# Table-building phase: loops renumbered from one, with semaphores given a starting credit

A Trainium2 kernel in raw Bass, reviewed for correctness before it was run.

## The reference

~~~python
import numpy as np
import jax
import jax.numpy as jnp
def _softmax(x, axis=-1):
    return jax.nn.softmax(x, axis=axis)
def _gelu(x):
    return jax.nn.gelu(x, approximate=True)
def _silu(x):
    return jax.nn.silu(x)
def _sigmoid(x):
    return jax.nn.sigmoid(x)
def _layernorm(x, axis=-1, eps=1e-05):
    m = jnp.mean(x, axis=axis, keepdims=True)
    v = jnp.var(x, axis=axis, keepdims=True)
    return (x - m) / jnp.sqrt(v + eps)
def _scatter_add(tgt, idx, src, axis=0):
    return tgt.at[idx].add(src)
def _segment_sum(src, seg, n):
    return jax.ops.segment_sum(src, seg, n)
kernel_name = 'mk_gnn_resnorm_d2_gnn_r32_b62c65'
def setup_inputs(seed: int=0):
    np.random.seed(seed)
    _w = jnp.asarray
    def _rec_inputs():
        import jax
        import jax.numpy as jnp
        _gk = jax.random.key(seed)
        x = -0.0003713 + 1 * jax.random.normal(jax.random.fold_in(_gk, 1), (3125, 256), jnp.float32)
        src = jax.random.randint(jax.random.fold_in(_gk, 2), (50000,), 0, 3125, jnp.int32)
        dst = jax.random.randint(jax.random.fold_in(_gk, 3), (50000,), 0, 3125, jnp.int32)
        _o = jnp.argsort(dst, stable=True)
        src = src[_o]
        dst = dst[_o]
        edge_type_16 = jax.random.randint(jax.random.fold_in(_gk, 12), (50000,), 0, 16, jnp.int32)
        edge_type_5 = jax.random.randint(jax.random.fold_in(_gk, 13), (50000,), 0, 5, jnp.int32)
        edge_weight1 = jax.random.uniform(jax.random.fold_in(_gk, 14), (50000, 1), jnp.float32, 0.0, 1)
        node_type_3 = jax.random.randint(jax.random.fold_in(_gk, 15), (3125,), 0, 3, jnp.int32)
        return (x, src, dst, edge_type_16, edge_type_5, edge_weight1, node_type_3)
    x, src, dst, edge_type_16, edge_type_5, edge_weight1, node_type_3 = _rec_inputs()
    def _L0_gnn_setup():
        import jax, jax.numpy as jnp
        import numpy as np
        N_NTYPES, N_ETYPES, H, D = (3, 5, 8, 32)
        N, E, C = (50000, 9375, 256)
        def typed_linear(x, W, types, n_types):
            out = jnp.zeros((x.shape[0], W.shape[-1]), x.dtype)
            for t in range(n_types):
                out = out + jnp.where((types == t)[:, None], x @ W[t], 0.0)
            return out
        key = jax.random.key(seed)
        ks = jax.random.split(key, 13)
        s_c = 1.0 / np.sqrt(C)
        s_d = 1.0 / np.sqrt(D)
        return {'x': jax.random.normal(ks[0], (N, C), jnp.float32), 'Wk': jax.random.normal(ks[1], (N_NTYPES, C, C), jnp.float32) * s_c, 'Wq': jax.random.normal(ks[2], (N_NTYPES, C, C), jnp.float32) * s_c, 'Wv': jax.random.normal(ks[3], (N_NTYPES, C, C), jnp.float32) * s_c, 'Ratt': jax.random.normal(ks[4], (N_ETYPES, H, D, D), jnp.float32) * s_d, 'Rmsg': jax.random.normal(ks[5], (N_ETYPES, H, D, D), jnp.float32) * s_d, 'pri': jax.random.uniform(ks[6], (N_ETYPES, H), jnp.float32), 'Wa': jax.random.normal(ks[7], (N_NTYPES, C, C), jnp.float32) * s_c, 'skip': jax.random.normal(ks[8], (N_NTYPES,), jnp.float32), 'src': jax.random.randint(ks[9], (E,), 0, N), 'dst': jax.random.randint(ks[10], (E,), 0, N), 'etype': jax.random.randint(ks[11], (E,), 0, N_ETYPES), 'ntype': jax.random.randint(ks[12], (N,), 0, N_NTYPES)}
    _L0_gnn_all = _L0_gnn_setup()
    _L0_gnn_in = {k: v for k, v in _L0_gnn_all.items() if k in ('Wk', 'Wq', 'Wv', 'Ratt', 'Rmsg', 'pri', 'Wa', 'skip')}
    del _L0_gnn_all
    def _L1_gnn_setup():
        import jax, jax.numpy as jnp
        import numpy as np
        N_NODES = 50000
        N_EDGES = 25000
        NUM_RELS = 16
        FEAT = 256
        OUT = 256
        key = jax.random.key(seed)
        ks = jax.random.split(key, 7)
        h = jax.random.normal(ks[0], (N_NODES, FEAT), dtype=jnp.float32)
        norm = jax.random.uniform(ks[1], (N_EDGES, 1), dtype=jnp.float32)
        weight = jax.random.normal(ks[2], (NUM_RELS, FEAT, OUT), dtype=jnp.float32) * 0.05
        gate_weight = jax.random.normal(ks[3], (NUM_RELS, FEAT, 1), dtype=jnp.float32) * 0.05
        src = jax.random.randint(ks[4], (N_EDGES,), 0, N_NODES)
        dst = jax.random.randint(ks[5], (N_EDGES,), 0, N_NODES)
        rel_type = jax.random.randint(ks[6], (N_EDGES,), 0, NUM_RELS)
        return {'h': h, 'norm': norm, 'weight': weight, 'gate_weight': gate_weight, 'src': src, 'dst': dst, 'rel_type': rel_type}
    _L1_gnn_all = _L1_gnn_setup()
    _L1_gnn_in = {k: v for k, v in _L1_gnn_all.items() if k in ('weight', 'gate_weight')}
    del _L1_gnn_all
    return {'x': x, 'src': src, 'dst': dst, 'edge_type_16': edge_type_16, 'edge_type_5': edge_type_5, 'edge_weight1': edge_weight1, 'node_type_3': node_type_3, 'L0_gnn_Wk': _L0_gnn_in['Wk'], 'L0_gnn_Wq': _L0_gnn_in['Wq'], 'L0_gnn_Wv': _L0_gnn_in['Wv'], 'L0_gnn_Ratt': _L0_gnn_in['Ratt'], 'L0_gnn_Rmsg': _L0_gnn_in['Rmsg'], 'L0_gnn_pri': _L0_gnn_in['pri'], 'L0_gnn_Wa': _L0_gnn_in['Wa'], 'L0_gnn_skip': _L0_gnn_in['skip'], 'L1_gnn_weight': _L1_gnn_in['weight'], 'L1_gnn_gate_weight': _L1_gnn_in['gate_weight']}
def reference(x, src, dst, edge_type_16, edge_type_5, edge_weight1, node_type_3, L0_gnn_Wk, L0_gnn_Wq, L0_gnn_Wv, L0_gnn_Ratt, L0_gnn_Rmsg, L0_gnn_pri, L0_gnn_Wa, L0_gnn_skip, L1_gnn_weight, L1_gnn_gate_weight):
    import jax
    import jax.numpy as jnp
    def _L0_gnn_ref(x, Wk, Wq, Wv, Ratt, Rmsg, pri, Wa, skip, src, dst, etype, ntype):
        import jax, jax.numpy as jnp
        import numpy as np
        N_NTYPES, N_ETYPES, H, D = (3, 5, 8, 32)
        N, E, C = (50000, 9375, 256)
        def typed_linear(x, W, types, n_types):
            out = jnp.zeros((x.shape[0], W.shape[-1]), x.dtype)
            for t in range(n_types):
                out = out + jnp.where((types == t)[:, None], x @ W[t], 0.0)
            return out
        n = x.shape[0]
        k = typed_linear(x, Wk, ntype, N_NTYPES).reshape(n, H, D)
        q = typed_linear(x, Wq, ntype, N_NTYPES).reshape(n, H, D)
        v = typed_linear(x, Wv, ntype, N_NTYPES).reshape(n, H, D)
        k_e = k[src]
        v_e = v[src]
        q_e = q[dst]
        kw = jnp.zeros_like(k_e)
        mv = jnp.zeros_like(v_e)
        for r in range(N_ETYPES):
            m = (etype == r)[:, None, None]
            kw = kw + jnp.where(m, jnp.einsum('ehd,hdf->ehf', k_e, Ratt[r]), 0.0)
            mv = mv + jnp.where(m, jnp.einsum('ehd,hdf->ehf', v_e, Rmsg[r]), 0.0)
        a = (kw * q_e).sum(-1) * pri[etype] / jnp.sqrt(jnp.asarray(D, x.dtype))
        amax = jax.ops.segment_max(a, dst, num_segments=n)
        ex = jnp.exp(a - amax[dst])
        denom = jax.ops.segment_sum(ex, dst, num_segments=n)
        attn = ex / denom[dst]
        h = jax.ops.segment_sum(mv * attn[..., None], dst, num_segments=n)
        h = h.reshape(n, H * D)
        h = typed_linear(h, Wa, ntype, N_NTYPES)
        alpha = jax.nn.sigmoid(skip)[ntype][:, None]
        return h * alpha + x * (1.0 - alpha)
    def _L1_gnn_ref(h, norm, weight, gate_weight, src, dst, rel_type):
        import jax, jax.numpy as jnp
        import numpy as np
        N_NODES = 50000
        N_EDGES = 25000
        NUM_RELS = 16
        FEAT = 256
        OUT = 256
        n_nodes = h.shape[0]
        all_msg = jnp.einsum('nf,rfo->rno', h, weight)
        msg = all_msg[rel_type, src] * norm
        all_gate = jnp.einsum('nf,rf->rn', h, gate_weight[..., 0])
        gate = jax.nn.sigmoid(all_gate[rel_type, src])[:, None]
        msg = msg * gate
        agg = jax.ops.segment_sum(msg, dst, num_segments=n_nodes)
        return jax.nn.relu(agg)
    x = _layernorm(x + _L0_gnn_ref(x, L0_gnn_Wk, L0_gnn_Wq, L0_gnn_Wv, L0_gnn_Ratt, L0_gnn_Rmsg, L0_gnn_pri, L0_gnn_Wa, L0_gnn_skip, src, dst, edge_type_5, node_type_3), axis=-1)
    x = _layernorm(x + _L1_gnn_ref(x, edge_weight1, L1_gnn_weight, L1_gnn_gate_weight, src, dst, edge_type_16), axis=-1)
    return x
_drawn_inputs = setup_inputs
def setup_inputs(seed=0):
    import zlib
    import numpy as np
    out = dict(_drawn_inputs(seed))
    spreads = {}
    factors = {}
    for name, (base, spread) in spreads.items():
        noise = np.random.default_rng([zlib.crc32(name.encode()), seed]).standard_normal(out[name].shape)
        drawn = base * np.exp(spread * noise) if base else spread * noise
        out[name] = jnp.asarray(drawn.astype(out[name].dtype))
    for name, factor in factors.items():
        out[name] = (out[name] * factor).astype(out[name].dtype)
    return out
~~~

## The kernel before

This version passed the check below.

Parts that the change does not touch are left out, as marked.

~~~python
from contextlib import ExitStack
import concourse.bass as bass
from concourse import mybir
F32 = mybir.dt.float32
I32 = mybir.dt.int32
ALU = mybir.AluOpType
ACT = mybir.ActivationFunctionType
AX = mybir.AxisListType
P = 128
C = 256
HALVES = C // P
H, D = 8, 32
NT, ET, RT = 3, 5, 16
N, E = 3125, 50000
NODES = 112
ROUNDS = -(-N // NODES)
NPAD = ROUNDS * NODES
U = 16
G, GU = 4, 4
ROUND_EDGES = P * U
EPAD = E + ROUND_EDGES
COUNT_COLS = -(-E // P)
FAR = 1 << 20
BIG = 1e30
ROW = 2 * C + H
SUPER = 4
STEPS = ROUNDS // SUPER
EPS = 1e-5
CHUNKS = RT // 2
LAST = ROUNDS // 2 - 1
STAGES = 2
FIELDS = 6
class Round:
    def __init__(self, eng, i, par):
        self.eng, self.i, self.par = eng, i, par
        self.number = 2 * i + par
        self.done = 2 * i + (par + 1)
# ... lines 38 to 44 left out
    def last(self):
        return Round(self.eng, self.i, 0) if self.par else Round(self.eng, self.i - 1, 1)
    def next(self):
        return Round(self.eng, self.i, 1) if self.par == 0 else Round(self.eng, self.i + 1, 0)
def settle(eng, sem):
    eng.wait_ge(sem, 1)
def wait(eng, sem, value):
    if not (isinstance(value, int) and value <= 0):
        eng.wait_ge(sem, value)
def build(nc, x, nt_rows, rec, norm, dst_grid, Wk, Wq, Wv, Ratt, Rmsg, pri, Wa, skip, Wr, gate_w, out):
    ktab = nc.dram_tensor("kv_table", [NPAD * ET, 2 * C], F32).ap()
    qtab = nc.dram_tensor("query_table", [NPAD, C], F32).ap()
    x1tab = nc.dram_tensor("x1_table", [NPAD, C], F32).ap()
    mtab = nc.dram_tensor("message_table", [NPAD * RT, C], F32).ap()
    ktab_n = ktab.rearrange("(n r) c -> n (r c)", r=ET)
    mtab_n = mtab.rearrange("(n r) c -> n (r c)", r=RT)
    ctx = ExitStack()
    with ctx:
        def sb(name, shape, dt=F32):
            return ctx.enter_context(nc.sbuf_tensor(name, shape, dt))
        def sem(name):
            return ctx.enter_context(nc.semaphore(name))
# ... lines 67 to 76 left out
        SN = SUPER * NODES
        xmT = arena[:, a1:a1 + NT * HALVES * SN].rearrange("p (t h n) -> p t h n", t=NT, h=HALVES)
        a2 = a1 + NT * HALVES * SN
        kvT = arena[:, a2:a2 + 4 * SN].rearrange("p (k h n) -> p k h n", k=2, h=HALVES)
        assert a2 + 4 * SN <= 2 * U * ROW
        wr = sb("wr", [P, HALVES, RT, C])
        mstage = sb("mstage", [P, STAGES, RT // STAGES, C])
# ... lines 84 to 86 left out
        onehot = sb("onehot", [P, 2, U, NODES])
        xm = onehot[:, :, :, :].rearrange("p a b c -> p (a b c)")[:NODES, 0:NT * SUPER * C].rearrange(
            "p (t s c) -> p t s c", t=NT, s=SUPER)
        onehotT = sb("onehotT", [P, U, P])
        tstage = sb("tstage", [P, 2, ET, 2 * C])
        qstage = sb("qstage", [P, SUPER, C])
        recs = sb("recs", [P, ROUNDS, U, FIELDS], I32)
        norms = sb("norms", [P, ROUNDS, U])
# ... lines 95 to 122 left out
        S = sb("S", [P, H, U])
        masks = sb("masks", [P, 2, H, U])
        FB = sb("FB", [P, 2, H, U])
# ... lines 126 to 146 left out
        bank = [ctx.enter_context(nc.psum_tensor(f"bank{k}", [P, 512], F32)) for k in range(8)]
# ... lines 148 to 154 left out
        cnt_summed, starts_ready, meta_ready, mask_ready = (sem(n) for n in (
            "cnt_summed", "starts_ready", "meta_ready", "mask_ready"))
        xm_ready, xm_used, t_filled, t_act, t_dve = (sem(n) for n in (
            "xm_ready", "xm_used", "t_filled", "t_act", "t_dve"))
        t_stored, q_stored = sems("t_stored", 2), sems("q_stored", 2)
        q_loaded, x_loaded = sems("q_loaded", 2), sems("x_loaded", 2)
        idx_ready, oh_ready = sems("idx_ready", 2), sem("oh_ready")
# ... lines 162 to 188 left out
        JOBS = ([("xT", t, h) for t in range(NT) for h in range(HALVES)]
                + [("kvT", k, h) for k in range(2) for h in range(HALVES)]
                + [("q", s) for s in range(SUPER)]
                + [("tab", s, q) for s in range(SUPER) for q in range(5)])
        NJ = len(JOBS)
        def on_act(k):
            return JOBS[k][0] in ("xT", "q") or (JOBS[k][0] == "tab" and (JOBS[k][1] + JOBS[k][2]) % 2 == 0)
        A_IDX, D_IDX = {}, {}
        for k in range(NJ):
            d_ = A_IDX if on_act(k) else D_IDX
            d_[k] = len(d_) + 1
        NA, ND = len(A_IDX), len(D_IDX)
        def rounds(eng, body):
            for par in range(2):
                body(Round(eng, 0, par))
            with eng.Fori(1, LAST) as i:
                for par in range(2):
                    body(Round(eng, i, par))
            for par in range(2):
                body(Round(eng, LAST, par))
        def table_part(eng, s, job, b):
            _, t, q = job
            st = tstage[:NODES, t % 2, :, :]
            wait(eng, t_stored[t % 2], s * 32 + 16 * (t // 2))
            if q < 4:
                return st[:, 0:4, q * P:(q + 1) * P], b[:NODES, :].rearrange("p (r n) -> p r n", r=4)
            return st[:, 4, :], b[:NODES, :]
        @block.sync
        def _(sp):
            sp.dma_start(grid_i, dst_grid).then_inc(ld_grid, 16)
            sp.dma_start(x_all, x.rearrange("(j p) c -> p j c", p=NODES)).then_inc(ld_x, 16)
            for k, w in enumerate((Wk, Wv, Wq)):
                sp.dma_start(w_in[k], w.rearrange("t (h p) n -> p t h n", p=P)).then_inc(ld_w, 16)
            sp.wait_ge(zeroed, 1)
            for k, r in enumerate((Ratt, Rmsg)):
                for h in range(H):
                    q = D * (h % 4)
                    sp.dma_start(rel[q:q + D, k, h // 4, :, q:q + D],
                                 r[:, h].rearrange("r d f -> d r f")).then_inc(ld_rel, 16)
            for h in range(H):
                q = D * (h % 4)
                sp.dma_start(pris[q:q + D, h // 4, :], pri[h:h + 1, :].to_broadcast([D, ET])).then_inc(ld_rel, 16)
            sp.wait_ge(starts_ready, 1)
            with sp.Fori(0, ROUNDS) as j:
                s = sp.value_load(starts[0:1, bass.ds(j, 1)], min_val=0, max_val=E)
                sp.dma_start(recs[:, bass.ds(j, 1), :, :].rearrange("p j u f -> p (j u f)"),
                             rec[bass.ds(s, ROUND_EDGES), :].rearrange("(p u) f -> p (u f)", p=P)).then_inc(ld_rec, 16)
                sp.dma_start(norms[:, bass.ds(j, 1), :].rearrange("p j u -> p (j u)"),
                             norm[bass.ds(s, ROUND_EDGES)].rearrange("(p u) -> p u", p=P)).then_inc(ld_rec, 16)
            with sp.Fori(0, STEPS) as s:
                for t in range(SUPER):
                    ks = [JOBS.index(("tab", t, q)) for q in range(5)]
                    sp.wait_ge(t_act, s * NA + max(A_IDX[k] for k in ks if k in A_IDX))
                    sp.dma_start(qtab[bass.ds(s * SN + t * NODES, NODES), :], qstage[:NODES, t, :]).then_inc(q_stored[t % 2], 16)
                    sp.wait_ge(t_dve, s * ND + max(D_IDX[k] for k in ks if k in D_IDX))
                    sp.dma_start(ktab_n[bass.ds(s * SN + t * NODES, NODES), :],
                                 tstage[:NODES, t % 2, :, :].rearrange("p r c -> p (r c)")).then_inc(t_stored[t % 2], 16)
            for k in range(2):
                sp.wait_ge(q_stored[k], 16 * ROUNDS // 2)
            def load(r):
                wait(sp, qe_used[U // 2 - 1], r.before)
                sp.dma_start(qb[:NODES, r.par, :], qtab[bass.ds(r.number * NODES, NODES), :]).then_inc(q_loaded[r.par], 16)
                wait(sp, xs_ready, r.before)
                sp.dma_start(xb[:NODES, r.par, :], x[bass.ds(r.number * NODES, NODES), :]).then_inc(x_loaded[r.par], 16)
            def store(f):
                sp.wait_ge(x1_ready, f.done)
                sp.dma_start(x1tab[bass.ds(f.number * NODES, NODES), :], x1[:NODES, f.par, :]).then_inc(x1_stored, 16)
                for b in range(STAGES):
                    sp.wait_ge(m_evac[(b + 1) * CHUNKS // STAGES - 1], f.done)
                    w = RT // STAGES * C
                    sp.dma_start(mtab_n[bass.ds(f.number * NODES, NODES), b * w:(b + 1) * w],
                                 mstage[:NODES, b, :, :].rearrange("p r c -> p (r c)")).then_inc(m_stored[b], 16)
            def l0(r):
                if not r.final:
                    load(r.next())
                if not r.first:
                    store(r.last())
            load(Round(sp, 0, 0))
            rounds(sp, l0)
            store(Round(sp, LAST, 1))
            sp.wait_ge(x1_stored, 16 * ROUNDS)
            def l1(r):
                wait(sp, l_z, r.before)
                sp.dma_start(xb[:NODES, r.par, :], x1tab[bass.ds(r.number * NODES, NODES), :]).then_inc(l_x[r.par], 16)
                if not r.first:
                    last(r.last())
            def last(f):
                sp.wait_ge(l_y, f.done)
                sp.dma_start(out[bass.ds(f.number * NODES, NODES), :], x1[:NODES, f.par, :]).then_inc(l_out, 16)
            rounds(sp, l1)
            last(Round(sp, LAST, 1))
            sp.wait_ge(l_out, 16 * ROUNDS)
        @block.gpsimd
        def _(pool):
            pool.memset(mstage[:, :, :, :], 0.0).then_inc(zeroed, 1)
            pool.memset(ident[:, :], 0.0).then_inc(pool_step, 1)
            pool.memset(ones[:, :], 1.0)
            pool.memset(eps[:, :], EPS)
            pool.memset(carry[:, 0, 0:1], -BIG)
            pool.memset(carry[:, 1, P:P + 1], -BIG)
            pool.memset(cell[:, :, :, :], 0.0).then_inc(pool_step, 1)
            pool.iota(iota_n[:, :], pattern=[[1, NODES]], base=0, channel_multiplier=0,
                      allow_small_or_imprecise_dtypes=True)
            pool.iota(base[:, :], pattern=[[NODES, ROUNDS]], base=0, channel_multiplier=0,
                      allow_small_or_imprecise_dtypes=True)
            pool.wait_ge(pool_step, 2)
            pool.memset(cell[:, 0, :, 0:1], 2 * BIG)
            pool.memset(cell[:, 1, :, U - 1:U], 2 * BIG)
            pool.affine_select(out=ident[:, :], in_=ident[:, :], compare_op=ALU.not_equal, fill=1.0,
                               base=0, pattern=[[-1, P]], channel_multiplier=1).then_inc(const_ready, 1)
            pool.dma_start(nt_i[:NODES, :], nt_rows).then_inc(ld_small, 16)
            pool.dma_start(skips[:, :], skip.rearrange("(a t) -> a t", a=1).to_broadcast([P, NT])).then_inc(ld_small, 16)
            pool.dma_start(gw[:, :, :], gate_w.rearrange("(h p) r -> p h r", p=P)).then_inc(ld_wr, 16)
            pool.dma_start(wa[:, :, :, :], Wa.rearrange("t (h p) n -> p t h n", p=P)).then_inc(ld_wr, 16)
            for h in range(HALVES):
                pool.dma_start(wr[:, h, :, :], Wr[:, h * P:(h + 1) * P, :].rearrange("r p n -> p r n")).then_inc(ld_wr, 16)
            for k in range(2):
                pool.wait_ge(t_stored[k], 16 * ROUNDS // 2)
            def gather(pair, table, width, indices, landed):
                for par in range(2):
                    settle(pool, const_ready)
                    pool.wait_ge(indices[par], pair)
                    for u in range(U):
                        pool.indirect_dma_start(kv[:, par, u, 0:width], None, table,
                                                bass.IndirectOffsetOnAxis(ap=idx[:, par, u:u + 1], axis=0)
                                                ).then_inc(landed[par][u // GU], 16)
            with pool.Fori(1, ROUNDS // 2 + 1) as pair:
                gather(pair, ktab, 2 * C, idx_ready, kv_landed)
            for b in range(STAGES):
                pool.wait_ge(m_stored[b], 16 * ROUNDS)
            pool.wait_ge(agg_done, ROUNDS)
            with pool.Fori(1, ROUNDS // 2 + 1) as pair:
                gather(pair, mtab, C, l_idx, l_landed)
        @block.tensor
        def _(pe):
            mm = nc.tensor.matmul
            pe.wait_ge(const_ready, 1)
            pe.wait_ge(counted, ROUNDS)
            mm(bank[0][0:1, 0:ROUNDS], ones[:, :], cnt[:, :], start=True, stop=True).then_inc(cnt_summed, 1)
            pe.wait_ge(starts_ready, 1)
            pe.wait_ge(ld_w, 48)
            pe.wait_ge(rel_ready, 2)
            with pe.Fori(0, STEPS) as s:
                wait(pe, t_act, s * NA)
                wait(pe, t_dve, s * ND)
                wait(pe, xm_ready, s + 1)
                for k, job in enumerate(JOBS):
                    b = bank[k % 8]
                    if k >= 8:
                        if on_act(k - 8):
                            pe.wait_ge(t_act, s * NA + A_IDX[k - 8])
                        else:
                            pe.wait_ge(t_dve, s * ND + D_IDX[k - 8])
                    if job[0] == "xT":
                        _, t, h = job
                        for q in range(SUPER):
                            last = nc.tensor.transpose(b[:, q * NODES:(q + 1) * NODES],
                                                       xm[:, t, q, h * P:(h + 1) * P], ident[:NODES, :NODES])
                    elif job[0] == "kvT":
                        _, kk, ho = job
                        if (kk, ho) == (0, 0):
                            pe.wait_ge(t_act, s * NA + 6)
                        for n, (t, h) in enumerate((t, h) for t in range(NT) for h in range(HALVES)):
                            last = mm(b[:, 0:SN], w_in[kk][:, t, h, ho * P:(ho + 1) * P], xmT[:, t, h, :],
                                      start=(n == 0), stop=(n == 2 * NT - 1))
                            if (kk, ho, n) == (0, 0, 0):
                                last.then_inc(xm_used, 1)
                    elif job[0] == "q":
                        for n, (t, h) in enumerate((t, h) for t in range(NT) for h in range(HALVES)):
                            c = job[1] * NODES
                            last = mm(b[:NODES, 0:C], xmT[:, t, h, c:c + NODES], w_in[2][:, t, h, :],
                                      start=(n == 0), stop=(n == 2 * NT - 1))
                    else:
                        _, t, q = job
                        c = t * NODES
                        if (t, q) == (0, 0):
                            pe.wait_ge(t_dve, s * ND + 4)
                        if q < 4:
                            kk, h = q // 2, q % 2
                            last = mm(b[:NODES, 0:4 * P], kvT[:, kk, h, c:c + NODES], rel[:, kk, h, 0:4, :],
                                      start=True, stop=True)
                        else:
                            for kk in range(2):
                                for h in range(2):
                                    o = (2 * kk + h) * P
                                    last = mm(b[:NODES, o:o + P], kvT[:, kk, h, c:c + NODES], rel[:, kk, h, 4, :],
                                              start=True, stop=True)
                    last.then_inc(t_filled, 1)
            wait(pe, t_act, STEPS * NA)
            wait(pe, t_dve, STEPS * ND)
            pe.wait_ge(ld_wr, 64)
            def turn_onehot(r, g):
                if g == 0:
                    pe.wait_ge(oh_ready, r.done)
                if g:
                    pe.wait_ge(ohT_ready[g - 1], r.done)
                else:
                    wait(pe, ohT_ready[G - 1], r.number)
                for q in range(GU):
                    last = nc.tensor.transpose(b_ohT[:NODES, q * P:(q + 1) * P],
                                               onehot[:, r.par, g * GU + q, :], ident[:, :])
                last.then_inc(ohT_filled[g], 1)
            def hand_queries(r, g):
                if g == 0:
                    pe.wait_ge(q_loaded[r.par], r.loads(1))
                pe.wait_ge(ohT_ready[g], r.done)
                for pr in range(2 * g, 2 * g + 2):
                    if pr >= 2:
                        pe.wait_ge(qe_used[pr - 2], r.done)
                    else:
                        wait(pe, qe_used[U // 2 - 2 + pr], r.number)
                    for q in range(2):
                        last = mm(b_qe[pr % 2][:, q * C:(q + 1) * C], onehotT[:NODES, 2 * pr + q, :],
                                  qb[:NODES, r.par, :], start=True, stop=True)
                    last.then_inc(qe_ready[pr], 1)
            def turn_h(f):
                pe.wait_ge(hm_ready, f.done)
                for h in range(HALVES):
                    wait(pe, m_evac[CHUNKS - 2 + h], f.number)
                    for t in range(NT):
                        last = nc.tensor.transpose(b_m[h][:, t * NODES:(t + 1) * NODES],
# ... lines 410 to 448 left out
            def aggregate(r, g):
                pe.wait_ge(weighted[g], r.done)
                if g == 0:
                    wait(pe, hN_ready, r.number)
                for u in range(g * GU, g * GU + GU):
                    last = mm(b_agg[:NODES, 0:C + H], onehot[:, r.par, u, :], kv[:, r.par, u, C:ROW],
# ... lines 455 to 489 left out
            rounds(pe, l0)
            f = Round(pe, LAST, 1)
            turn_h(f)
            project(f)
            turn_x1(f)
            gates(f)
            for c in range(CHUNKS):
                message(f, c)
            def l1(r):
                wait(pe, l_z, r.before)
                pe.wait_ge(l_oh, r.done)
                for u in range(U):
                    if u % GU == 0:
                        pe.wait_ge(l_landed[r.par][u // GU], r.loads(GU))
                    last = mm(bank[r.par][:NODES, 0:C], onehot[:, r.par, u, :], kv[:, r.par, u, 0:C],
                              start=(u == 0), stop=(u == U - 1))
                last.then_inc(l_agg, 1)
            wait(pe, qe_used[U // 2 - 1], ROUNDS)
            rounds(pe, l1)
        @block.scalar
        def _(act):
            a = nc.scalar.activation
            act.wait_ge(ld_small, 32)
            a(alpha[:, :], skips[:, :], ACT.Exp, scale=-1.0).then_inc(alpha_exp, 1)
            with act.Fori(0, STEPS) as s:
                for k, job in enumerate(JOBS):
                    if not on_act(k):
                        continue
                    act.wait_ge(t_filled, s * NJ + (k + 1))
                    b = bank[k % 8]
                    if job[0] == "xT":
                        o, i = xmT[:, job[1], job[2], :], b[:, 0:SN]
                    elif job[0] == "q":
                        t = job[1]
                        wait(act, q_stored[t % 2], s * 32)
                        o, i = qstage[:NODES, t, :], b[:NODES, 0:C]
                    else:
                        o, i = table_part(act, s, job, b)
                    a(o, i, ACT.Copy).then_inc(t_act, 1)
            def spread_masks(r):
                wait(act, backT, r.number)
                j = bass.ds(r.number, 1)
                a(masks[:, :, :, :], edge_mask[:, j, :, :].rearrange("p j k u -> p (j k) u").unsqueeze(2)
                  .broadcast_to([P, 2, H, U]), ACT.Copy)
                a(gsum[:, :, :], ends[:, j, :].rearrange("p j k -> p (j k)").unsqueeze(2)
                  .broadcast_to([P, 2, H]), ACT.Copy).then_inc(masks_ready, 1)
            def keep_onehotT(r, g):
                act.wait_ge(ohT_filled[g], r.done)
                a(onehotT[:NODES, g * GU:(g + 1) * GU, :], b_ohT[:NODES, :].rearrange("p (a b) -> p a b", a=GU),
                  ACT.Copy).then_inc(ohT_ready[g], 1)
            def keep_hT(f):
                for h in range(HALVES):
                    act.wait_ge(hT_filled[h], f.done)
                    a(hmT[:, h, :, :], b_m[h][:, 0:NT * NODES].rearrange("p (t n) -> p t n", t=NT),
                      ACT.Copy).then_inc(hT_ready[h], 1)
            def residual(f):
                act.wait_ge(x_loaded[f.par], f.loads(1))
                wait(act, z_ready, f.number)
                a(xs[:NODES, :], xb[:NODES, f.par, :], ACT.Copy,
                  scale=keep[:NODES, bass.ds(f.number, 1)]).then_inc(xs_ready, 1)
            def deviation(f):
                act.wait_ge(mv_ready, f.done)
                a(sd[:NODES, :], mv[:NODES, 1:2], ACT.Sqrt, bias=eps[:NODES, :]).then_inc(sd_ready, 1)
            def keep_x1T(f):
                act.wait_ge(x1T_filled, f.done)
                a(x1T[:, :, :], b_tmp[:, 0:C - 2 * (P - NODES)].rearrange("p (h n) -> p h n", h=HALVES),
                  ACT.Copy).then_inc(x1T_ready, 1)
                act.wait_ge(gate_psum, f.done)
                a(eg[:NODES, :], b_out[:NODES, C:C + RT], ACT.Exp, scale=-1.0).then_inc(eg_ready, 1)
            def keep_message(f, c):
                b = c * STAGES // CHUNKS
                if c == 0:
                    act.wait_ge(gate_ready, f.done)
                if c % (CHUNKS // STAGES) == 0:
                    wait(act, m_stored[b], f.stores_before())
                act.wait_ge(m_filled[c], f.done)
                for k in range(2):
                    q = 2 * c + k
# ... lines 568 to 570 left out
            def keep_carry(r):
                act.wait_ge(carryT, r.done)
                a(carry_in[:, :, :], b_tmp[:H, :].rearrange("p (k n) -> p k n", k=4), ACT.Copy).then_inc(carry_copied, 1)
            def exps(r):
                act.wait_ge(d_ready, r.done)
                a(kv[:, r.par, :, 2 * C:ROW], dd[:, :, :].rearrange("p h u -> p u h"), ACT.Exp).then_inc(ex_ready, 1)
            act.wait_ge(meta_ready, 1)
            act.wait_ge(mask_ready, 1)
            def prepare(r):
                keep_onehotT(r, 0)
                keep_onehotT(r, 1)
            def l0(r):
# ... lines 583 to 595 left out
                exps(r)
                if not r.final:
                    prepare(r.next())
                if f:
                    for c in range(2, CHUNKS):
                        keep_message(f, c)
            prepare(Round(act, 0, 0))
            rounds(act, l0)
            f = Round(act, LAST, 1)
            keep_hT(f)
            residual(f)
            deviation(f)
            keep_x1T(f)
            for c in range(CHUNKS):
                keep_message(f, c)
            def l1(f):
                act.wait_ge(l_mv, f.done)
                a(sd[:NODES, :], mv[:NODES, 1:2], ACT.Sqrt, bias=eps[:NODES, :]).then_inc(l_sd, 1)
            rounds(act, l1)
        @block.vector
        def _(dve):
            v = nc.vector
            dve.wait_ge(ld_grid, 16)
            v.tensor_copy(grid_f, grid_i).then_inc(grid_ready, 1)
            dve.wait_ge(grid_ready, 1)
            for j in range(ROUNDS):
                v.tensor_scalar(grid_o, grid_f, float(j * NODES), None, ALU.is_lt, ALU.add,
                                accum_out=cnt[:, j:j + 1]).then_inc(counted, 1)
                dve.wait_ge(counted, j + 1)
            dve.wait_ge(cnt_summed, 1)
            v.tensor_copy(starts[:, :], bank[0][0:1, 0:ROUNDS]).then_inc(starts_ready, 1)
            step = [0]
            def link(ins):
                step[0] += 1
                ins.then_inc(meta_step, 1)
                dve.wait_ge(meta_step, step[0])
            dve.wait_ge(ld_small, 32)
            dve.wait_ge(alpha_exp, 1)
            for t in range(NT):
                link(v.tensor_scalar(nmask[:NODES, :, t], nt_i[:NODES, :], float(t), None, ALU.is_equal))
            link(v.tensor_scalar_add(alpha[:, :], alpha[:, :], 1.0))
            link(v.reciprocal(alpha[:, :], alpha[:, :]))
            for t in range(NT):
                link(v.tensor_scalar(calpha[:NODES, :, t], nmask[:NODES, :, t], alpha[:NODES, t:t + 1], None, ALU.mult))
            link(v.tensor_reduce(keep[:NODES, :], calpha[:NODES, :, :], AX.X, ALU.add))
            v.tensor_scalar(keep[:NODES, :], keep[:NODES, :], -1.0, 2.0, ALU.mult, ALU.add).then_inc(mask_ready, 1)
            dve.wait_ge(ld_rel, 24 * 16)
            for h in range(HALVES):
                v.scalar_tensor_tensor(rel[:, 0, h, :, :], rel[:, 0, h, :, :], float(D) ** -0.5,
                                       pris[:, h, :].unsqueeze(2).broadcast_to([P, ET, P]),
                                       ALU.mult, ALU.mult).then_inc(rel_ready, 1)
            dve.wait_ge(ld_x, 16)
            with dve.Fori(0, STEPS) as s:
                wait(dve, xm_used, s)
                for t in range(NT):
                    for q in range(SUPER):
                        j = bass.ds(s * SUPER + q, 1)
                        last = v.tensor_scalar(xm[:, t, q, :], x_all[:, j, :].rearrange("p j c -> p (j c)"),
                                               nmask[:NODES, j, t], None, ALU.mult)
                last.then_inc(xm_ready, 1)
                for k, job in enumerate(JOBS):
                    if on_act(k):
                        continue
                    dve.wait_ge(t_filled, s * NJ + (k + 1))
                    b = bank[k % 8]
                    if job[0] == "kvT":
                        o, i = kvT[:, job[1], job[2], :], b[:, 0:SN]
                    else:
                        o, i = table_part(dve, s, job, b)
                    v.tensor_copy(o, i).then_inc(t_dve, 1)
            dve.wait_ge(ld_rec, 32 * ROUNDS)
            dve.wait_ge(const_ready, 1)
            field = lambda k: recs[:, :, :, k]
            link(v.tensor_tensor(dstl[:, :, :], field(3), base[:, :].unsqueeze(2).broadcast_to([P, ROUNDS, U]), ALU.subtract))
            for k in range(2):
                link(v.tensor_tensor(same[:, :, k, :], field(3), field(4 + k), ALU.is_equal))
                link(v.tensor_scalar(same[:, :, k, :], same[:, :, k, :], -1.0, BIG, ALU.add, ALU.mult))
            link(v.tensor_copy(edge_mask[:, :, :, :], same[:, :, :, :]))
            link(v.memset(edge_mask[:, :, 0, 0:1], -BIG))
            link(v.memset(edge_mask[:, :, 1, U - 1:U], -BIG))
            for k in range(2):
                tmp = [cgrid[:, q * ROUNDS * U:(q + 1) * ROUNDS * U] for q in range(2)]
                link(v.tensor_copy(tmp[0].rearrange("p (j u) -> p j u", u=U), same[:, :, k, :]))
                c = cell[:, k, :, :].rearrange("p j u -> p (j u)")
                if k == 0:
                    link(v.tensor_tensor_scan(tmp[1], c, tmp[0], 0.0, ALU.add, ALU.min))
                else:
                    link(v.tensor_tensor_scan(tmp[1][:, ::-1], c[:, ::-1], tmp[0][:, ::-1], 0.0, ALU.add, ALU.min))
                link(v.tensor_copy(reach[:, :, k, :], tmp[1].rearrange("p (j u) -> p j u", u=U)))
            link(v.tensor_copy(ends[:, :, 0], reach[:, :, 0, U - 1]))
            v.tensor_copy(ends[:, :, 1], reach[:, :, 1, 0]).then_inc(meta_ready, 1)
            dve.wait_ge(meta_ready, 1)
            dve.wait_ge(t_filled, STEPS * NJ)
            def row_index(r, fields, types, signal):
                j = bass.ds(r.number, 1)
                f = lambda k: recs[:, j, :, k].rearrange("p j u -> p (j u)")
                v.scalar_tensor_tensor(idx[:, r.par, :], f(0), float(types), f(fields), ALU.mult, ALU.add).then_inc(signal[r.par], 1)
            def make_onehot(r, signal):
                d = dstl[:, bass.ds(r.number, 1), :].rearrange("p j u -> p (j u)").unsqueeze(2).broadcast_to([P, U, NODES])
                v.tensor_tensor(onehot[:, r.par, :, :], iota_n[:, :].unsqueeze(1).broadcast_to([P, U, NODES]), d,
                                ALU.is_equal).then_inc(signal, 1)
            def score(r, g):
                dve.wait_ge(kv_landed[r.par][g], r.loads(GU))
                for pr in range(2 * g, 2 * g + 2):
                    dve.wait_ge(qe_ready[pr], r.done)
                    k = kv[:, r.par, 2 * pr:2 * pr + 2, 0:C]
                    ins = v.tensor_tensor(k, k, b_qe[pr % 2][:, :].rearrange("p (a c) -> p a c", a=2), ALU.mult)
                    ins.then_inc(qe_used[pr], 1)
                dve.wait_ge(qe_used[2 * g], r.done)
                dve.wait_ge(qe_used[2 * g + 1], r.done)
                for u in range(g * GU, g * GU + GU, 4):
                    v.tensor_reduce(S[:, :, u:u + 4].rearrange("p h u -> p u h"),
                                    kv[:, r.par, u:u + 4, 0:C].rearrange("p u (h d) -> p u h d", h=H),
                                    AX.X, ALU.add).then_inc(scored[g], 1)
            def normalise(f):
# ... lines 711 to 718 left out
                dve.wait_ge(hN_ready, f.done)
                wait(dve, hT_filled[HALVES - 1], f.number)
                for t in range(NT):
                    last = v.tensor_scalar(hm[:NODES, t, :], hN[:NODES, :], calpha[:NODES, bass.ds(f.number, 1), t],
                                           None, ALU.mult)
                last.then_inc(hm_ready, 1)
# ... lines 725 to 733 left out
            def norm_rows(f):
                dve.wait_ge(sd_ready, f.done)
                v.reciprocal(rstd[:NODES, :], sd[:NODES, :]).then_inc(rstd_ready, 1)
                dve.wait_ge(rstd_ready, f.done)
                wait(dve, x1_stored, f.stores_before())
                v.tensor_scalar(x1[:NODES, f.par, :], z[:NODES, :], mv[:NODES, 0:1], rstd[:NODES, 0:1],
                                ALU.subtract, ALU.mult).then_inc(x1_ready, 1)
            def make_gates(f):
                dve.wait_ge(eg_ready, f.done)
                v.tensor_scalar_add(eg1[:NODES, :], eg[:NODES, :], 1.0).then_inc(eg1_ready, 1)
                dve.wait_ge(eg1_ready, f.done)
                wait(dve, m_evac[CHUNKS - 1], f.number)
                v.reciprocal(gate[:NODES, :], eg1[:NODES, :]).then_inc(gate_ready, 1)
            def softmax(r):
# ... lines 748 to 754 left out
            def softmax_carry(r):
# ... lines 756 to 760 left out
                pn = b_out[:, C + RT:C + RT + 2 * H].rearrange("p (k h) -> p k h", k=2).unsqueeze(3).broadcast_to([P, 2, H, U])
                re = reach[:, bass.ds(r.number, 1), :, :].rearrange("p j k u -> p (j k) u").unsqueeze(2).broadcast_to([P, 2, H, U])
                v.tensor_tensor(m2[:, :, :, :], pn, re, ALU.add).then_inc(m_a, 1)
                dve.wait_ge(m_a, r.done)
# ... lines 765 to 776 left out
            def l0(r):
# ... lines 778 to 793 left out
                softmax_carry(r)
                wait(dve, agg_done, r.number)
                if not r.final:
                    make_onehot(r.next(), oh_ready)
# ... lines 798 to 807 left out
            def finish(f):
                wait(dve, l_y, f.number)
                dve.wait_ge(l_agg, f.done)
                dve.wait_ge(l_x[f.par], f.loads(1))
# ... lines 812 to 820 left out
                dve.wait_ge(l_rstd, f.done)
                wait(dve, l_out, f.stores_before())
                v.tensor_scalar(x1[:NODES, f.par, :], z[:NODES, :], mv[:NODES, 0:1], rstd[:NODES, 0:1],
                                ALU.subtract, ALU.mult).then_inc(l_y, 1)
            def l1(r):
                wait(dve, l_agg, r.before)
                make_onehot(r, l_oh0)
                dve.wait_ge(l_oh0, r.done)
                w = norms[:, bass.ds(r.number, 1), :].rearrange("p j u -> p (j u)").unsqueeze(2).broadcast_to([P, U, NODES])
                o = onehot[:, r.par, :, :]
                v.tensor_tensor(o, o, w, ALU.mult).then_inc(l_oh, 1)
# ... lines 832 to 836 left out
            row_index(Round(dve, 0, 1), 2, RT, l_idx)
            wait(dve, x1_stored, 16 * ROUNDS)
            rounds(dve, l1)
            finish(Round(dve, LAST, 1))
def kernel(**inputs):
    import numpy as np
    import concourse.bacc as bacc
    from concourse.bass_utils import run_bass_kernel_spmd
    given = {k: np.asarray(v) for k, v in inputs.items()}
# ... lines 846 to 872 left out
    for name, a in arrays.items():
        sent[f"in_{name}"] = np.ascontiguousarray(a)
        args[name] = nc.dram_tensor(f"in_{name}", a.shape, mybir.dt.from_np(a.dtype), kind="ExternalInput").ap()
    out = nc.dram_tensor("out", (NPAD, C), F32, kind="ExternalOutput").ap()
# ... lines 877 to 880 left out
~~~

## The change

The table-building phase runs seven super-steps over SP, PE, ACT and DVE, and its first trip used to wait on semaphores for zero. The change counts the steps from 1 to STEPS and gives each recycling semaphore one step's worth of increments at the top of its owning engine's program. Every wait in the phase then has a positive target and becomes a plain `wait_ge`. Row offsets and the waits that close the phase are shifted by one step to match.

~~~diff
--- before.py
+++ after.py
@@ -208,14 +208,17 @@
                 body(Round(eng, LAST, par))
         def table_part(eng, s, job, b):
             _, t, q = job
             st = tstage[:NODES, t % 2, :, :]
-            wait(eng, t_stored[t % 2], s * 32 + 16 * (t // 2))
+            eng.wait_ge(t_stored[t % 2], s * 32 + 16 * (t // 2))
             if q < 4:
                 return st[:, 0:4, q * P:(q + 1) * P], b[:NODES, :].rearrange("p (r n) -> p r n", r=4)
             return st[:, 4, :], b[:NODES, :]
         @block.sync
         def _(sp):
+            for k in range(2):
+                sp.sem_inc(t_stored[k], 32)
+                sp.sem_inc(q_stored[k], 32)
             sp.dma_start(grid_i, dst_grid).then_inc(ld_grid, 16)
             sp.dma_start(x_all, x.rearrange("(j p) c -> p j c", p=NODES)).then_inc(ld_x, 16)
             for k, w in enumerate((Wk, Wv, Wq)):
                 sp.dma_start(w_in[k], w.rearrange("t (h p) n -> p t h n", p=P)).then_inc(ld_w, 16)
@@ -234,18 +237,18 @@
                 sp.dma_start(recs[:, bass.ds(j, 1), :, :].rearrange("p j u f -> p (j u f)"),
                              rec[bass.ds(s, ROUND_EDGES), :].rearrange("(p u) f -> p (u f)", p=P)).then_inc(ld_rec, 16)
                 sp.dma_start(norms[:, bass.ds(j, 1), :].rearrange("p j u -> p (j u)"),
                              norm[bass.ds(s, ROUND_EDGES)].rearrange("(p u) -> p u", p=P)).then_inc(ld_rec, 16)
-            with sp.Fori(0, STEPS) as s:
+            with sp.Fori(1, STEPS + 1) as s:
                 for t in range(SUPER):
                     ks = [JOBS.index(("tab", t, q)) for q in range(5)]
                     sp.wait_ge(t_act, s * NA + max(A_IDX[k] for k in ks if k in A_IDX))
-                    sp.dma_start(qtab[bass.ds(s * SN + t * NODES, NODES), :], qstage[:NODES, t, :]).then_inc(q_stored[t % 2], 16)
+                    sp.dma_start(qtab[bass.ds(s * SN + (t - SUPER) * NODES, NODES), :], qstage[:NODES, t, :]).then_inc(q_stored[t % 2], 16)
                     sp.wait_ge(t_dve, s * ND + max(D_IDX[k] for k in ks if k in D_IDX))
-                    sp.dma_start(ktab_n[bass.ds(s * SN + t * NODES, NODES), :],
+                    sp.dma_start(ktab_n[bass.ds(s * SN + (t - SUPER) * NODES, NODES), :],
                                  tstage[:NODES, t % 2, :, :].rearrange("p r c -> p (r c)")).then_inc(t_stored[t % 2], 16)
             for k in range(2):
-                sp.wait_ge(q_stored[k], 16 * ROUNDS // 2)
+                sp.wait_ge(q_stored[k], 16 * (ROUNDS // 2 + 2))
             def load(r):
                 wait(sp, qe_used[U // 2 - 1], r.before)
                 sp.dma_start(qb[:NODES, r.par, :], qtab[bass.ds(r.number * NODES, NODES), :]).then_inc(q_loaded[r.par], 16)
                 wait(sp, xs_ready, r.before)
@@ -302,9 +305,9 @@
             pool.dma_start(wa[:, :, :, :], Wa.rearrange("t (h p) n -> p t h n", p=P)).then_inc(ld_wr, 16)
             for h in range(HALVES):
                 pool.dma_start(wr[:, h, :, :], Wr[:, h * P:(h + 1) * P, :].rearrange("r p n -> p r n")).then_inc(ld_wr, 16)
             for k in range(2):
-                pool.wait_ge(t_stored[k], 16 * ROUNDS // 2)
+                pool.wait_ge(t_stored[k], 16 * (ROUNDS // 2 + 2))
             def gather(pair, table, width, indices, landed):
                 for par in range(2):
                     settle(pool, const_ready)
                     pool.wait_ge(indices[par], pair)
@@ -321,18 +324,20 @@
                 gather(pair, mtab, C, l_idx, l_landed)
         @block.tensor
         def _(pe):
             mm = nc.tensor.matmul
+            pe.sem_inc(t_filled, NJ)
+            pe.sem_inc(xm_used, 1)
             pe.wait_ge(const_ready, 1)
             pe.wait_ge(counted, ROUNDS)
             mm(bank[0][0:1, 0:ROUNDS], ones[:, :], cnt[:, :], start=True, stop=True).then_inc(cnt_summed, 1)
             pe.wait_ge(starts_ready, 1)
             pe.wait_ge(ld_w, 48)
             pe.wait_ge(rel_ready, 2)
-            with pe.Fori(0, STEPS) as s:
-                wait(pe, t_act, s * NA)
-                wait(pe, t_dve, s * ND)
-                wait(pe, xm_ready, s + 1)
+            with pe.Fori(1, STEPS + 1) as s:
+                pe.wait_ge(t_act, s * NA)
+                pe.wait_ge(t_dve, s * ND)
+                pe.wait_ge(xm_ready, s)
                 for k, job in enumerate(JOBS):
                     b = bank[k % 8]
                     if k >= 8:
                         if on_act(k - 8):
@@ -373,10 +378,10 @@
                                     o = (2 * kk + h) * P
                                     last = mm(b[:NODES, o:o + P], kvT[:, kk, h, c:c + NODES], rel[:, kk, h, 4, :],
                                               start=True, stop=True)
                     last.then_inc(t_filled, 1)
-            wait(pe, t_act, STEPS * NA)
-            wait(pe, t_dve, STEPS * ND)
+            pe.wait_ge(t_act, (STEPS + 1) * NA)
+            pe.wait_ge(t_dve, (STEPS + 1) * ND)
             pe.wait_ge(ld_wr, 64)
             def turn_onehot(r, g):
                 if g == 0:
                     pe.wait_ge(oh_ready, r.done)
@@ -508,11 +513,12 @@
             rounds(pe, l1)
         @block.scalar
         def _(act):
             a = nc.scalar.activation
+            act.sem_inc(t_act, NA)
             act.wait_ge(ld_small, 32)
             a(alpha[:, :], skips[:, :], ACT.Exp, scale=-1.0).then_inc(alpha_exp, 1)
-            with act.Fori(0, STEPS) as s:
+            with act.Fori(1, STEPS + 1) as s:
                 for k, job in enumerate(JOBS):
                     if not on_act(k):
                         continue
                     act.wait_ge(t_filled, s * NJ + (k + 1))
@@ -520,9 +526,9 @@
                     if job[0] == "xT":
                         o, i = xmT[:, job[1], job[2], :], b[:, 0:SN]
                     elif job[0] == "q":
                         t = job[1]
-                        wait(act, q_stored[t % 2], s * 32)
+                        act.wait_ge(q_stored[t % 2], s * 32)
                         o, i = qstage[:NODES, t, :], b[:NODES, 0:C]
                     else:
                         o, i = table_part(act, s, job, b)
                     a(o, i, ACT.Copy).then_inc(t_act, 1)
@@ -614,8 +620,9 @@
             rounds(act, l1)
         @block.vector
         def _(dve):
             v = nc.vector
+            dve.sem_inc(t_dve, ND)
             dve.wait_ge(ld_grid, 16)
             v.tensor_copy(grid_f, grid_i).then_inc(grid_ready, 1)
             dve.wait_ge(grid_ready, 1)
             for j in range(ROUNDS):
@@ -644,13 +651,13 @@
                 v.scalar_tensor_tensor(rel[:, 0, h, :, :], rel[:, 0, h, :, :], float(D) ** -0.5,
                                        pris[:, h, :].unsqueeze(2).broadcast_to([P, ET, P]),
                                        ALU.mult, ALU.mult).then_inc(rel_ready, 1)
             dve.wait_ge(ld_x, 16)
-            with dve.Fori(0, STEPS) as s:
-                wait(dve, xm_used, s)
+            with dve.Fori(1, STEPS + 1) as s:
+                dve.wait_ge(xm_used, s)
                 for t in range(NT):
                     for q in range(SUPER):
-                        j = bass.ds(s * SUPER + q, 1)
+                        j = bass.ds(s * SUPER + (q - SUPER), 1)
                         last = v.tensor_scalar(xm[:, t, q, :], x_all[:, j, :].rearrange("p j c -> p (j c)"),
                                                nmask[:NODES, j, t], None, ALU.mult)
                 last.then_inc(xm_ready, 1)
                 for k, job in enumerate(JOBS):
@@ -684,9 +691,9 @@
                 link(v.tensor_copy(reach[:, :, k, :], tmp[1].rearrange("p (j u) -> p j u", u=U)))
             link(v.tensor_copy(ends[:, :, 0], reach[:, :, 0, U - 1]))
             v.tensor_copy(ends[:, :, 1], reach[:, :, 1, 0]).then_inc(meta_ready, 1)
             dve.wait_ge(meta_ready, 1)
-            dve.wait_ge(t_filled, STEPS * NJ)
+            dve.wait_ge(t_filled, (STEPS + 1) * NJ)
             def row_index(r, fields, types, signal):
                 j = bass.ds(r.number, 1)
                 f = lambda k: recs[:, j, :, k].rearrange("p j u -> p (j u)")
                 v.scalar_tensor_tensor(idx[:, r.par, :], f(0), float(types), f(fields), ALU.mult, ALU.add).then_inc(signal[r.par], 1)
~~~

## The check

The check is the build for the chip, then a run in the instruction-level simulator with its race detector on. The run must end, and the outputs must be finite and agree with the reference within bounds. The ways it can end:

A. it passes
B. a data race: two accesses to the same memory (SBUF, PSUM or DRAM) that nothing orders, a PSUM bank conflict among them
C. a semaphore race: a wait that different increments can meet, or an increment or clear that is not ordered with a wait and can change what the wait sees
D. deadlock or hang: instructions wait on each other for ever, whether the build finds the cycle, the simulator stops, or the run times out
E. NaN or inf turns up in an output or on the way
F. wrong values: finite, but they differ from the reference by more than the check allows
G. a read of memory that was never written or still holds another tile's data, or an access out of bounds
H. the build refuses the kernel: no space, an operand or instruction that the hardware rules do not allow, or a check of the builder such as low-precision accumulation
I. the chip stops the program with an error

## The review, before the run

The constants are ROUNDS = 28, STEPS = 7 and SN = 448. JOBS has 6 + 4 + 4 + 20 = 34 entries. ACT takes 6 xT, 4 q and 10 tab jobs, so NA = 20; DVE takes 4 kvT and 10 tab jobs, so ND = 14.

**DMA semaphores given a credit (least trusted).** SP runs `sp.sem_inc(t_stored[k], 32)` and the same for `q_stored` before any DMA. The Trainium skill's DMA page advises a dedicated DMA semaphore that is zero at first DMA use, and these two start at 32.
- The credit and the DMA increments still form one ordered chain. SP executes the credit first and issues every store on these semaphores later in its program.
- A wait for 32 at s=1 is therefore met by the credit alone.
- Table t=2 waits for 48, which is the credit plus the t=0 store. The t=2 store cannot be in flight then, because SP issues it only after the t=2 evacuations, and those wait for 48.
- At s=2, t=0 waits for 64, which is both stores of step 1. All targets stay multiples of 16.
- For `q_stored`, ACT's four q copies precede its tab copies. SP waits for tab counts before storing, so no store of the current step mixes into the `s * 32` wait.
- Totals are 32 + 14·16 = 256 = 16·(28//2 + 2), which matches the final waits on SP and Pool.

**t_act and t_dve.** ACT and DVE each add their own credit first, then one per job.
- At s=1, PE's opening waits are 20 and 14, met by the credits.
- The inner waits `s * NA + A_IDX[k - 8]`, `s * NA + 6` and `s * ND + 4` all have the credit beneath them.
- The ends are 20 + 7·20 = 160 = 8·NA and 14 + 98 = 112 = 8·ND, which match the closing waits.
- SP's waits use the same base.

**t_filled.** PE adds 34, then 34 per step. Consumers wait for `s * NJ + (k + 1)`, which is 35 for the first job. The final DVE wait is 8·34 = 272, exactly the total, so `onehot` (aliasing `xm`) is not overwritten early.

**xm handshake.** `xm_used` starts at 1, so DVE passes at s=1. At s=2 it needs 2, which comes from step 1's first kvT matmul, after all transposes in PE order. `xm_ready` has no credit, and PE waits for `s`: 1 on the first trip, after DVE's first fill. That equals the old `s + 1`.

**Deadlock.** Each credit stands at the head of its engine's block, before any wait, so no engine needs another's progress to obtain it. After that the dependency order is unchanged.

**Addresses.** `s * SN + (t - SUPER) * NODES` gives 0 at s=1, t=0 and 3024 at s=7, t=3, ending at 3136 = NPAD. `s * SUPER + (q - SUPER)` covers 0 to 27. Negative constants on a loop variable already occur in the passing kernel: `Round(self.eng, self.i - 1, 1)` indexes DRAM and SBUF with 2i − 1 inside `Fori(1, LAST)`.

**Data hazards.** No buffer, bank or access size changes. Waits that were no-ops in the first step now join a credit. Bank reuse at distance 8 and `tstage` reuse at distance 2 are ordered as before. The Pool gather into `kv`, which shares the arena, still follows every table store.

**Numerics and initialisation.** The same instructions run on the same slices in the same order.

**Remaining doubts.** The builder or race detector might object to `sem_inc` on a semaphore that DMAs also raise, or to the call itself. An omitted line might use an old total, but every visible user of the credited semaphores has been shifted. The omitted lines before JOBS cannot refer to NA, ND or NJ.

Chances: A 80%, B 3%, C 6%, D 3%, E 0.5%, F 1.5%, G 1%, H 4%, I 1%.

Forecast: A

## The result

The version passed the check.

## Which parts matter

Each of these was run through the same check:

- the change without its part at lines 238 to 247 (from `with sp.Fori(0, STEPS) as s:`) of the kernel before: failed with a data race ("RaceCondition: Single-core race (core 0) / READ(qstage) without proper synchronization with prior op WRITE(qstage) which is Activation instruction #8, but this READ is only synchronized with Activation instructions through #0. The current op is SDMA packets on HWDGE queue of SP (qSPDynamicHW) engines 0,1,2,3,4,5,6,7,8,9,10,11,12,13,14,15 (#85 on engine 0). / Prior Instruction I-1826 : ACT Activation wait:S[q_stored0]>=R[Activation_tmp_1823] out=[dt.float32@qstage_set:[[1024, 112], [1, 256]]] in=[dt.float32@bank2_set:[[512, 112], [1, 256]], 0, 1, 0] func=")
- the change without its part at lines 331 to 378 (from `with pe.Fori(0, STEPS) as s:`) of the kernel before: failed with a data race ("RaceCondition: Single-core race (core 0) / READ(arena) without proper synchronization with prior op WRITE(arena) which is Activation instruction #2, but this READ is only synchronized with Activation instructions through #1. / Prior Instruction I-1803 : ACT Activation wait:S[t_filled]>=R[Activation_tmp_1800] out=[dt.float32@arena_set+11776:[[16640, 128], [1, 448]]] in=[dt.float32@bank0_set:[[512, 128], [1, 448]], 0, 1, 0] func=ActivationFunctionType.Copy  update:S[t_act]++1")
- the change without its part at lines 618 to 688 (from `dve.wait_ge(ld_grid, 16)`) of the kernel before: read memory that it had not written, or went out of bounds ("RuntimeError: Attempt to read data for psum tensor bank6 (id: 7) accessed memory that's uninitialized")

## Why

The change holds because counter, credit and target move together. Each recycled semaphore gets one step of increments from the engine that feeds it or issues its DMAs, and its waits rise by the same amount. The three runs with a part left out show consumers that kept the old numbering and met credited semaphores.

**SP stores.** SP waits for `s * NA + max(A_IDX[...])`. For table t=0 the largest ACT index is 13, so the first target is 33, above the credit of 20 from `act.sem_inc(t_act, NA)`. With SP's part left out, the target is 13, which the credit already meets. SP then reads `qstage` early. The detector names Activation #8 as the unordered write. Counting from one, that is the Exp, six xT copies and the first q copy of the first trip, from bank 10 % 8 = 2, as printed.

**PE's use of xmT.** The first kvT matmul waits for `s * NA + 6`, which is 26 on the first trip: the credit plus six xT copies. With PE's part left out, the target is 6, below the credit of 20. PE reads `arena` without ordering against Activation #2. That is the first xT copy after the Exp, out of `bank0`.

**DVE's reads of PSUM.** DVE's first job is k = 6 in bank 6. Its wait is `s * NJ + (k + 1)` = 41, above the credit of 34. With DVE's part left out, it is 7, already met by `pe.sem_inc(t_filled, NJ)`. That part, from line 618 on, also holds DVE's own credit on `t_dve`, so PE's opening wait for 14 is not met at that moment either. DVE then reads a bank that no matmul has filled, and the tool reports `bank6` as uninitialised. The same slip gives a race in two runs and an uninitialised read in the third.

**Staging rows.** Table t=2 waits for 48 on `t_stored[0]`: the credit of 32 plus the t=0 store. The t=2 store cannot add to it early, because SP issues that store only after ACT and DVE have made the t=2 copies, and both wait for 48 first. For `q_stored`, the next step waits for both stores t=0 and t=2 (64 at s=2).

**xm.** `xm_used` starts at 1, so DVE's first fill passes. The second needs 2, from the first kvT matmul, which follows every transpose in PE order. `xm_ready` has no credit, so PE waits for `s`, equal to the old `s + 1`.

**Closing waits.** 16·(14 + 2) = 256 = 32 + 14·16 for the DMA semaphores. The others are 8·20 = 160, 8·14 = 112 and 8·34 = 272. By the counts, Pool's old target of 224 would be met with the last two stores on each semaphore open. The gather also waits on `idx_ready`, which `row_index` raises after DVE's table loop, and DVE's last copies there wait for 240, so the last store on each semaphore is the one left unguarded; that case is not run.

**Addresses.** `s * SN + (t - SUPER) * NODES` runs from 0 to 3024, so the rows are unchanged.

Not settled by these runs: the credits one at a time, the waits in `table_part`, ACT's loop and Pool's closing wait. The full pass covers them only in combination.

## On a chip

The Trainium skill's page "DMA: Bandwidth & Descriptors" says that a DMA semaphore must be zero at first DMA use, and here `t_stored` and `q_stored` hold 32 by then. The simulator and its race detector accepted this. Nothing shown tests it on a chip.

## The review in hindsight

The forecast was right. The deciding step was to check each first-trip target against its credit and then the totals: 35 against 34 on `t_filled`, `s * NA + 6` having "the credit beneath" it, and 256, 160, 112 and 272 at the close. The first-trip margins are what the runs with a part left out removed.

It also picked the sensible weak place, the credit on DMA semaphores. It closed the ordering question by showing that the t=2 store cannot count towards the wait for 48. The doubt about the builder or the detector objecting to `sem_inc` could not be closed from the code; the run closed it.

The review stopped short of saying what a half-applied shift would do. In these runs a stale target already met by a credit did not hang. It passed at once, and the consumer read early.

## What to carry to other kernels

When a semaphore is given a starting credit, list every wait on it, on all engines, and check that each first-trip target exceeds the credit by the increments of whatever real work must come first. A single consumer left on the old numbering can be released at once: in the runs here that gave two data races and one read of unfilled PSUM. Check the totals at the closing waits by the same sum, and for DMA semaphores check that no later DMA can supply the count that an earlier one owes. The DMA page's wording, zero at first DMA use, speaks against such a credit on a DMA semaphore; here the simulator and its race detector accepted it on `t_stored` and `q_stored`, whose DMAs SP issues after the credit, and nothing shown tests it on a chip.
